# A change to a kernel

A Trainium2 kernel in raw Bass. Each change is traced through the code before it is run; then its result is given, and at the end why.

## The inputs

From the reference program:

~~~python
kernel_name = 'mk_seq_preln_d1_jaxref_r8_046dd5'
~~~

The reference program's inputs, by name, type and shape:

~~~text
L0_attn_hidden_states: float32 [8, 512, 256]
L0_attn_q_w: float32 [2048, 256]
L0_attn_q_b: float32 [2048]
L0_attn_k_w: float32 [2048, 256]
L0_attn_k_b: float32 [2048]
L0_attn_v_w: float32 [2048, 256]
L0_attn_v_b: float32 [2048]
L0_attn_a_w: float32 [16, 256]
L0_attn_a_b: float32 [16]
L0_attn_b_w: float32 [16, 256]
L0_attn_b_b: float32 [16]
L0_attn_og_w: float32 [2048, 256]
L0_attn_o_w: float32 [256, 2048]
L0_attn_o_b: float32 [256]
L0_ffn_w_fc: float32 [640, 256]
L0_ffn_w_proj: float32 [256, 640]
~~~

## The kernel

This version passes the check below. Parts that the changes do not touch are left out, as marked.

~~~python
from contextlib import ExitStack
import concourse.bass as bass
from concourse import mybir
ALU = mybir.AluOpType
ACT = mybir.ActivationFunctionType
AX_X = mybir.AxisListType.X
F32 = mybir.dt.float32
F16 = mybir.dt.float16
BF16 = mybir.dt.bfloat16
I32 = mybir.dt.int32
P = 128
TOK = 8 * 512
HID = 256
KH = HID // P
HEADS = 16
WIDE = HEADS * P
CHUNK = 64
BLK = 512
TILES = BLK // P
NBLK = TOK // BLK
NTILE = TOK // P
GROUP = 4
GW = GROUP * P
FFN = 640
KF = FFN // P
LN_CHUNK = 8
RING = 3
TBANKS = 3
UNITS = NBLK * HEADS
NORM_STEPS = 14
RSQRT_GUESS = 0x5F3759DF
LN_EPS = 1e-5
L2_EPS = 1e-12
ds = bass.ds
def low(n):
    return isinstance(n, int) and n <= 0
def build(nc, x, wq, wk, wv, wg, wo, wb, bq, bk, bv, bv_row, bb, bo, wfc, wpr, out):
    x_v = x.rearrange("(b t p) h -> b p t h", t=TILES, p=P)
    x_c = x.rearrange("(c t p) h -> c p t h", t=LN_CHUNK, p=P)
    out_v = out.rearrange("(b t p) h -> b p t h", t=TILES, p=P)
    mid = nc.dram_tensor("mid_rows", [NBLK, P, TILES * HID], F32, kind="Internal").ap()
    with ExitStack() as whole:
        def sb(name, shape, dt, ctx=whole):
            return ctx.enter_context(nc.sbuf_tensor(name, shape, dt))
        def pb(name, shape, ctx, dt=F32):
            return ctx.enter_context(nc.psum_tensor(name, shape, dt))
        def sem(name, ctx=whole):
            return ctx.enter_context(nc.semaphore(name))
# ... lines 49 to 59 left out
        bv_b = sb("bv_b", [P, WIDE], F32)
        bo_b = sb("bo_b", [P, HID], F32)
        ident = sb("ident", [P, P], F32)
# ... lines 63 to 70 left out
        QK, V, G, O, B = range(5)
        def wcol(w, part, k, start, n):
            return w[:, part, ds(k * WIDE + start, n)]
        with ExitStack() as part:
# ... lines 75 to 86 left out
            stats = sb("stats", [P, LN_CHUNK, 6], F32, part)
# ... lines 88 to 133 left out
            RAWS = [(wq, wq_s, QK), (wk, wk_s, QK), (wv, wv_s, V), (wg, wg_s, G), (wo, wo_s, O)]
            NORMS = ((0, 1), (2,), (3,), (4,))
            POOL_LOWER = (1, 2, 3, 4)
            SMALL = 4 * 16
            NWIDE = 4 * 16
            NX = NTILE // LN_CHUNK
            PAIRS = NTILE // 2
# ... lines 141 to 144 left out
            def _(sp):
                def load_x(c):
                    if c >= 2:
                        sp.wait_ge(s_xn, (c - 1) * LN_CHUNK)
                    sp.dma_start(xc[:, c % 2, :].rearrange("p (t h) -> p t h", h=HID), x_c[c]).then_inc(s_x[c % 2], 16)
                def load_raw(j):
                    if j >= RING:
                        sp.wait_ge(s_whi, j - RING + 1)
                        sp.wait_ge(s_wlo[j - RING], 1)
                    sp.dma_start(raw[:, j % RING, :], RAWS[j][0]).then_inc(s_raw[j], 16)
                load_x(0)
                for dst, src in ((wb_raw[:, :], wb), (bq_c[:, :], bq), (bk_c[:, :], bk), (bv_c[:, :], bv)):
                    sp.dma_start(dst, src).then_inc(s_small, 16)
                load_raw(0)
                load_x(1)
                load_raw(1)
                for dst, src, n in ((bb_b, bb, HEADS), (bo_b, bo, HID)):
                    sp.dma_start(dst[:, :], bass.AP(src.tensor, 0, [[0, P], [1, n]])).then_inc(s_wide, 16)
                sp.dma_start(wfc_r[:, :], wfc).then_inc(s_wide, 16)
                sp.dma_start(wpr_r, wpr).then_inc(s_wide, 16)
                load_raw(2)
                load_x(2)
                load_x(3)
                load_raw(3)
                sp.wait_ge(s_tern, 1)
                sp.dma_start(bv_b[:, :], bass.AP(bv_row.tensor, 0, [[0, P], [1, WIDE]])).then_inc(s_bv, 16)
                load_raw(4)
            @block.gpsimd
            def _(pool):
                pool.memset(ident[:, :], 0.0).then_inc(s_const, 1)
                pool.memset(mask[:, :], 1.0).then_inc(s_const, 1)
                pool.wait_ge(s_const, 2)
                pool.affine_select(out=ident[:, :], in_=ident[:, :], compare_op=ALU.not_equal, fill=1.0, base=0,
                                   pattern=[[-1, P]], channel_multiplier=1).then_inc(s_const, 1)
                pool.affine_select(out=mask[:, :], in_=mask[:, :], compare_op=ALU.is_ge, fill=0.0, base=0,
                                   pattern=[[1, P]], channel_multiplier=-1).then_inc(s_const, 1)
                pool.wait_ge(s_const, 4)
                pool.memset(mask[0:CHUNK, CHUNK:P], 0.0).then_inc(s_const, 1)
                pool.memset(ones16[:, :], 1.0).then_inc(s_const, 1)
                pool.memset(ones_bf[:, :], 1.0).then_inc(s_const, 1)
                pool.memset(ones_f[:, :], 1.0).then_inc(s_const, 1)
                for j in POOL_LOWER:
                    pool.wait_ge(s_whi, j + 1)
                    _, dst, _ = RAWS[j]
                    pool.tensor_tensor(dst[:, 1, :], raw[:, j % RING, :], dst[:, 0, :], ALU.subtract).then_inc(s_wlo[j], 1)
# ... lines 190 to 251 left out
                def link(ins):
                    chain[0] += 1
                    ins.then_inc(s_chain, 1)
                    dve.wait_ge(s_chain, chain[0])
# ... lines 256 to 389 left out
            def _(pe):
# ... lines 391 to 448 left out
                pe.wait_ge(s_bt, 1)
                pe.transpose(ps_t[0][0:1, 0:P], tiny[:, 3:4], ident[:, :]).then_inc(s_bt, 1)
                pe.wait_ge(s_bt, 3)
                pe.matmul(ps_t[1][:, 0:1], ones_f[0:1, :], tiny[0:1, 4:5], start=True, stop=True).then_inc(s_bt, 1)
        with ExitStack() as part:
# ... lines 454 to 456 left out
            k_sq = sb("k_sq", [P, 2, BLK], F32, part)
            q_sl = sb("q_sl", [P, 2, BLK], F16, part)
            k_sl = sb("k_sl", [P, 2, BLK], F16, part)
            v_f = sb("v_f", [P, 2, GW], F32, part)
            v_s = sb("v_s", [P, 2, 2 * TILES * GW], F16, part)
            gate = sb("gate", [P, 2 * TILES * GW], F32, part)
            pr_f = sb("pr_f", [P, 2, BLK], F32, part)
            pr_s = sb("pr_s", [P, 2, 2, BLK], F16, part)
            og = sb("og", [P, 2, BLK], F32, part)
            ogT = sb("ogT", [P, 2, 2, BLK], F16, part)
            rows = sb("rows", [P, TILES * HID], F32, part)
            t_n = sb("t_n", [P, 8], F32, part)
            a_n = sb("a_n", [P, 8], F32, part)
            y_n = sb("y_n", [P, 8], F32, part)
            c_k = sb("c_k", [P, 2, TILES], F32, part)
# ... lines 472 to 486 left out
            s_tr = sem("s_tr", part)
# ... lines 488 to 492 left out
            s_vhi = sem("s_vhi", part)
            s_gate = sem("s_gate", part)
            s_phi = sem("s_phi", part)
# ... lines 496 to 498 left out
            s_vf = sem("s_vf", part)
            s_newton = sem("s_newton", part)
            s_p = sem("s_p", part)
            s_og = sem("s_og", part)
            s_olo = sem("s_olo", part)
            s_mid = sem("s_mid", part)
            s_qsl = sem("s_qsl", part)
            s_ksl = sem("s_ksl", part)
            s_vlo = sem("s_vlo", part)
            s_plo = sem("s_plo", part)
            s_bias = sem("s_bias", part)
            s_rows = sem("s_rows", part)
            s_kept = sem("s_kept", part)
            PARTS = ((0, 0), (0, 1), (1, 0))
            def where(b, hg, s):
                g = NBLK_GROUPS * b + hg
                return GROUP * g + s, g
            NBLK_GROUPS = HEADS // GROUP
# ... lines 517 to 525 left out
                return b, pos, g if s >= lag else g - 1, (s - lag) % GROUP
            def walk(eng, slot, finish):
                slots = [(hg, s) for hg in range(NBLK_GROUPS) for s in range(GROUP)]
                for hg, s in slots[:GROUP]:
                    slot(0, hg, s)
                with eng.Fori(0, NBLK - 1) as b:
                    for hg, s in slots[GROUP:]:
                        slot(b, hg, s)
                    for hg, s in slots[:GROUP]:
                        slot(b + 1, hg, s)
                for hg, s in slots[GROUP:]:
                    slot(NBLK - 1, hg, s)
                for s in range(3):
                    slot(NBLK, 0, s)
                finish()
            def live(u, lag):
                return not isinstance(u, int) or 0 <= u - lag < UNITS
            block = part.enter_context(nc.Block())
            @block.tensor
            def _(pe):
# ... lines 546 to 553 left out
                def values(w, t, blk, hg):
                    if not low(w - 1):
                        pe.wait_ge(s_qlo, w - 1)
                        pe.wait_ge(s_qsq, w - 1)
                    if not low(w):
                        pe.wait_ge(s_vf, w)
                    wide_tile(ps_qv, wv_s, t, blk, hg, s_v)
# ... lines 561 to 567 left out
                def slot(b, hg, s):
# ... lines 569 to 644 left out
                    if live(u, 2):
                        pe.wait_ge(s_og, u - 1)
                        if not low(u - 2):
                            pe.wait_ge(s_olo, u - 2)
                            pe.wait_ge(s_ohi, u - 2)
                        for t in range(TILES):
                            last = pe.transpose(ps_tr[:, t * P:(t + 1) * P], og[:, par, t * P:(t + 1) * P], ident[:, :])
                        last.then_inc(s_tr, 1)
                for t in range(2):
                    values(t, t, 0, 0)
# ... lines 655 to 657 left out
            def _(act):
                def values(w, t, blk, hg):
                    at = (hg % 2) * (TILES * GW) + t * GW
                    act.wait_ge(s_vf, w + 1)
                    if not low(w - 4):
                        act.wait_ge(s_pv, w - 4)
                    act.activation(v_s[:, 0, ds(at, GW)], v_f[:, t % 2, :], ACT.Copy).then_inc(s_vhi, 1)
                    act.wait_ge(s_g, w + 1)
                    if not low(w - 4):
                        act.wait_ge(s_og, w - 4)
                    act.activation(gate[:, ds(at, GW)], ps_kg[:, :], ACT.Silu, scale=unscale[:, G:G + 1]).then_inc(s_gate, 1)
                def projection(u, par, head, done, ps, bias, dst, sq, hi, sqd):
                    if not live(u, 0):
                        return
                    act.wait_ge(done, u + 1)
                    if not low(u - 1):
                        act.wait_ge(s_score, u - 1)
                    act.activation(dst[:, par, 0, :], ps[:, :], ACT.Identity, bias=bias[:, head:head + 1]).then_inc(hi, 1)
                    if not low(u - 1):
                        act.wait_ge(s_norm, u - 1)
                    act.activation(sq[:, par, :], ps[:, :], ACT.Square, bias=bias[:, head:head + 1]).then_inc(sqd, 1)
                def slot(b, hg, s):
                    u, g = where(b, hg, s)
                    par = s % 2
                    if live(u, 3):
                        act.wait_ge(s_tr, u - 2)
                        if not low(u - 3):
                            act.wait_ge(s_acc, u - 3)
                        act.activation(ogT[:, (s - 3) % 2, 0, :], ps_tr[:, :], ACT.Copy).then_inc(s_ohi, 1)
                    projection(u, par, hg * GROUP + s, s_q, ps_qv, bq_c, q_s, q_sq, s_qhi, s_qsq)
                    if live(u, 2):
                        act.wait_ge(s_p, u - 1)
                        if not low(u - 3):
                            act.wait_ge(s_pv, u - 3)
                        act.activation(pr_s[:, par, 0, :], pr_f[:, par, :], ACT.Copy).then_inc(s_phi, 1)
                    projection(u, par, hg * GROUP + s, s_k, ps_kg, bk_c, k_s, k_sq, s_khi, s_ksq)
                    if live(u, -2):
                        values(u + 2, (s + 2) % TILES, *group_ahead(b, hg, s))
                values(0, 0, 0, 0)
                values(1, 1, 0, 0)
                walk(act, slot, lambda: None)
            @block.vector
            def _(dve):
                def values(w, t, blk, hg):
                    col = hg * GW
                    dve.wait_ge(s_v, w + 1)
                    if not low(w - 1):
                        dve.wait_ge(s_vhi, w - 1)
                        dve.wait_ge(s_vlo, w - 1)
                    dve.tensor_tensor(v_f[:, t % 2, :], ps_qv[:, :], bv_b[:, ds(col, GW)], ALU.add).then_inc(s_vf, 1)
                def newton(step, u, prev, blk, head):
                    if step == 0:
                        dve.wait_ge(s_norm, u)
                        if not low(u - 1):
                            dve.wait_ge(s_newton, NORM_STEPS * (u - 1))
                        ins = dve.tensor_scalar(t_n[:, :], ps_nm[:, 0:8], 1.0 / P, eps_sq[:, :], ALU.mult, ALU.max)
                    else:
                        dve.wait_ge(s_newton, NORM_STEPS * (u - 1) + step)
                    if step == 1:
                        ins = dve.tensor_scalar(a_n[:, :].bitcast(I32), t_n[:, :].bitcast(I32), 1, None,
# ... lines 718 to 734 left out
                    ins.then_inc(s_newton, 1)
                def output_tile(t, u, par, head):
                    at = (head // GROUP % 2) * (TILES * GW)
                    ins = dve.scalar_tensor_tensor(out=og[:, par, t * P:(t + 1) * P], in0=ps_pv[:, t * P:(t + 1) * P],
                                                   scalar=c_q[:, par, t:t + 1], in1=gate[:, ds(at + t * GW + head % GROUP * P, P)],
                                                   op0=ALU.mult, op1=ALU.mult)
                    if t == TILES - 1:
                        ins.then_inc(s_og, 1)
                def slot(b, hg, s):
# ... lines 744 to 771 left out
                    if live(u, 2):
                        _, out_head, grp, _ = back(b, hg, s, 2)
                        dve.wait_ge(s_pv, u - 1)
                        dve.wait_ge(s_gate, GROUP * grp + GROUP)
                        dve.wait_ge(s_newton, NORM_STEPS * (u - 1))
                        if not low(u - 3):
                            dve.wait_ge(s_tr, u - 3)
                    for t in range(TILES):
                        if live(u, 2):
                            output_tile(t, u, par, out_head)
                        if live(u, 1):
                            for step in range(5 + 1 * t, 5 + 1 * (t + 1)):
                                newton(step, u, prev, blk, head)
                    if live(u, 1):
                        for step in range(5 + 1 * TILES, NORM_STEPS):
                            newton(step, u, prev, blk, head)
                        dve.wait_ge(s_score, u)
                        dve.wait_ge(s_newton, NORM_STEPS * (u - 1) + 13)
                        if not low(u - 2):
                            dve.wait_ge(s_phi, u - 2)
                            dve.wait_ge(s_plo, u - 2)
                        for t in range(TILES):
                            last = dve.scalar_tensor_tensor(out=pr_f[:, prev, t * P:(t + 1) * P],
                                                            in0=ps_sc[:, t * P:(t + 1) * P], scalar=c_k[:, prev, t:t + 1],
                                                            in1=mask[:, :], op0=ALU.mult, op1=ALU.mult)
                        last.then_inc(s_p, 1)
                def rows_out(b):
                    dve.wait_ge(s_acc, HEADS * b)
                    dve.wait_ge(s_bias, b)
                    for i in range(2):
                        half = slice(i * 512, (i + 1) * 512)
                        ins = dve.scalar_tensor_tensor(out=rows[:, half], in0=ps_acc[:, half], scalar=out_unscale[:, :],
                                                       in1=rows[:, half], op0=ALU.mult, op1=ALU.add)
                    ins.then_inc(s_mid, 1)
                values(0, 0, 0, 0)
                values(1, 1, 0, 0)
                walk(dve, slot, lambda: rows_out(NBLK))
            @block.gpsimd
            def _(pool):
                def values(w, t, blk, hg):
                    at = (hg % 2) * (TILES * GW) + t * GW
                    pool.wait_ge(s_vhi, w + 1)
                    if not low(w - 4):
                        pool.wait_ge(s_pv, w - 4)
                    pool.tensor_tensor(v_s[:, 1, ds(at, GW)], v_f[:, t % 2, :], v_s[:, 0, ds(at, GW)],
                                       ALU.subtract).then_inc(s_vlo, 1)
                def slot(b, hg, s):
                    u, g = where(b, hg, s)
                    par = s % 2
                    if live(u, 0):
                        for sq, sl, ready, done in ((q_sq, q_sl, s_qsq, s_qsl), (k_sq, k_sl, s_ksq, s_ksl)):
                            pool.wait_ge(ready, u + 1)
                            if not low(u - 1):
                                pool.wait_ge(s_norm, u - 1)
                            pool.tensor_tensor(sl[:, par, :], sq[:, par, :], sq[:, par, :].bitcast(BF16)[:, 1::2],
                                               ALU.subtract).then_inc(done, 1)
                    if live(u, -2):
                        values(u + 2, (s + 2) % TILES, *group_ahead(b, hg, s))
                    if live(u, 1):
                        prev = (s - 1) % 2
                        pool.wait_ge(s_phi, u)
                        if not low(u - 2):
                            pool.wait_ge(s_pv, u - 2)
                        pool.tensor_tensor(pr_s[:, prev, 1, :], pr_f[:, prev, :], pr_s[:, prev, 0, :],
                                           ALU.subtract).then_inc(s_plo, 1)
                    if s == 0 and hg == 0 and not isinstance(b, int):
                        rows_in(b)
                def rows_in(b):
                    pool.wait_ge(s_rows, 16 * b)
                    pool.tensor_tensor(rows[:, :].rearrange("p (t h) -> p t h", h=HID),
                                       rows[:, :].rearrange("p (t h) -> p t h", h=HID),
                                       bo_b[:, :].unsqueeze(1).broadcast_to((P, TILES, HID)), ALU.add).then_inc(s_bias, 1)
                values(0, 0, 0, 0)
                values(1, 1, 0, 0)
                walk(pool, slot, lambda: rows_in(NBLK))
            @block.sync
            def _(sp):
                rows3 = rows[:, :].rearrange("p (t h) -> p t h", h=HID)
                def load(b):
                    sp.dma_start(rows3, x_v[ds(b, 1), :, :, :].rearrange("b p t h -> (b p) t h")).then_inc(s_rows, 16)
                def keep(b):
                    sp.wait_ge(s_mid, b + 1)
                    sp.dma_start(mid[ds(b, 1), :, :].rearrange("b p n -> (b p) n"), rows[:, :]).then_inc(s_kept, 16)
                    sp.wait_ge(s_kept, 16 * b + 16)
                load(0)
                with sp.Fori(0, NBLK - 1) as b:
                    keep(b)
                    load(b + 1)
                keep(NBLK - 1)
        with ExitStack() as part:
            mrows = sb("mrows", [P, 2, TILES * HID], F32, part)
            mn = sb("mn", [P, 2, TILES * HID], F32, part)
            yT = sb("yT", [P, 2, 2, KH * BLK], F16, part)
            r_f = sb("r_f", [P, KF, BLK], F32, part)
            h_f = sb("h_f", [P, 2, BLK], F32, part)
            h_s = sb("h_s", [P, 2, 2, KF * BLK], F16, part)
            res = sb("res", [P, 2, TILES * HID], F32, part)
            pause = sb("pause", [P, 1], F32, part)
            st2 = sb("st2", [P, TILES, 6], F32, part)
            mv2 = sb("mv2", [P, TILES, 2], F32, part)
            t2 = sb("t2", [P, TILES], F32, part)
            a2 = sb("a2", [P, TILES], F32, part)
            y2 = sb("y2", [P, TILES], F32, part)
            ps_y = pb("ps_y", [P, KH * BLK], part)
            ps_h = pb("ps_h", [P, 4, BLK], part)
            ps_o = pb("ps_o", [P, TILES * HID], part)
            f_rows = [sem(f"f_rows{i}", part) for i in range(2)]
            f_back = [sem(f"f_back{i}", part) for i in range(2)]
            f_out = [sem(f"f_out{i}", part) for i in range(2)]
            f_norm = sem("f_norm", part)
            f_chain = sem("f_chain", part)
            f_t = sem("f_t", part)
            f_thi = sem("f_thi", part)
            f_tlo = sem("f_tlo", part)
# ... lines 886 to 894 left out
            def gap(f, par):
                return 2 if par == 0 and f < 2 else 4
            def steps(step):
                def stages(j):
                    return dict(add=j > 1, out=j > 0, turn=j + 1 < NBLK, norm=j + 2 < NBLK)
                def run(eng):
                    for j in range(2):
                        step(j, j % 2, **stages(j))
                    with eng.Fori(1, NBLK // 2 - 1) as pair:
                        for i in range(2):
                            step(2 * pair + i, i, **stages(2))
                    for j in range(NBLK - 2, NBLK):
                        step(j, j % 2, **stages(j))
                return run
            block = part.enter_context(nc.Block())
            @block.sync
            def _(sp):
                def rows_of(b):
                    return mid[ds(b, 1), :, :].rearrange("b p n -> (b p) n")
                def load_norm(b, par):
                    if not low(b - 1):
                        sp.wait_ge(f_norm, b - 1)
                    sp.dma_start(mrows[:, par, :], rows_of(b)).then_inc(f_rows[par], 16)
                def load_back(b, par):
                    sp.dma_start(res[:, par, :], rows_of(b)).then_inc(f_back[par], 16)
                def store(b, par):
                    sp.wait_ge(f_res, b + 1)
                    sp.dma_start(out_v[ds(b, 1), :, :, :].rearrange("b p t h -> (b p) t h"),
                                 res[:, par, :].rearrange("p (t h) -> p t h", h=HID)).then_inc(f_out[par], 16)
                    sp.wait_ge(f_out[par], 16 * ((b - par) // 2 + 1))
                load_norm(0, 0)
                load_norm(1, 1)
                load_back(0, 0)
                load_back(1, 1)
                load_norm(2, 0)
                load_norm(3, 1)
                with sp.Fori(0, NBLK // 2 - 2) as pair:
                    for i in range(2):
                        load_norm(2 * pair + (i + 4), i)
                        store(2 * pair + i, i)
                        load_back(2 * pair + (i + 2), i)
                for b in range(NBLK - 4, NBLK):
                    store(b, b % 2)
                    if b + 2 < NBLK:
                        load_back(b + 2, b % 2)
            @block.tensor
            def _(pe):
                def turn_rows(b, par):
                    pe.wait_ge(f_norm, b + 1)
                    if not low(b):
                        pe.wait_ge(f_thi, b)
                        pe.wait_ge(f_tlo, b)
                    for k in range(KH):
                        for t in range(TILES):
                            last = pe.transpose(ps_y[:, k * BLK + t * P:k * BLK + (t + 1) * P],
                                                mn[:, par, t * HID + k * P:t * HID + (k + 1) * P], ident[:, :])
                    last.then_inc(f_t, 1)
                def hidden(b, par, f):
                    n = KF * b + f
# ... lines 954 to 976 left out
                                                 wpr_t[:, f * HID:(f + 1) * HID], start=(i == 0), stop=(i == 2 * KF - 1))
                                i += 1
                    last.then_inc(f_o, 1)
                def step(j, par, add, out, turn, norm):
                    for f in range(KF):
                        hidden(j, par, f)
                        if turn and f == 2:
                            turn_rows(j + 1, 1 - par)
                    if out:
                        output(j - 1, 1 - par)
# ... lines 987 to 990 left out
            def _(act):
                def upper(b, par):
                    act.wait_ge(f_t, b + 1)
                    if not low(b - 1):
                        act.wait_ge(f_h, KF * b - KF)
                    act.activation(yT[:, par, 0, :], ps_y[:, :], ACT.Copy).then_inc(f_thi, 1)
                def relu(b, par, f):
                    n = KF * b + f
                    act.wait_ge(f_h, n + 1)
                    if not low(b):
                        act.wait_ge(f_sq, n - KF + 1)
                    act.activation(r_f[:, f, :], ps_h[:, hidden_bank(f, par), :], ACT.Relu).then_inc(f_relu, 1)
                def square_hi(b, par, f):
                    act.wait_ge(f_relu, KF * b + (f + 1))
                    if f == 0 and not low(b - 1):
                        act.wait_ge(f_o, b - 1)
                    act.activation(h_s[:, par, 0, f * BLK:(f + 1) * BLK], r_f[:, f, :], ACT.Square).then_inc(f_hi, 1)
                def step(j, par, add, out, turn, norm):
                    relu(j, par, 0)
                    for f in range(1, KF):
                        relu(j, par, f)
                        square_hi(j, par, f - 1)
                        if turn and f == 2:
                            upper(j + 1, 1 - par)
                    square_hi(j, par, KF - 1)
                upper(0, 0)
                steps(step)(act)
            @block.vector
            def _(dve):
                LINKS = 13
                def stats(b, par):
                    dve.wait_ge(f_rows[par], 16 * ((b - par) // 2 + 1))
                    for t in range(TILES):
                        ins = dve.bn_stats(st2[:, t, :], mrows[:, par, t * HID:(t + 1) * HID])
                    ins.then_inc(f_chain, 1)
                def link(i, b):
                    dve.wait_ge(f_chain, (LINKS + 1) * b + (i + 1))
                    if i == 0:
                        dve.memset(pause[:, :], 0.0)
                        for t in range(TILES):
                            ins = dve.bn_aggr(mv2[:, t, :], st2[:, t, :])
                    elif i == 1:
                        ins = dve.tensor_scalar(t2[:, :], mv2[:, :, 1], LN_EPS, None, ALU.add)
                    elif i == 2:
                        ins = dve.tensor_scalar(a2[:, :].bitcast(I32), t2[:, :].bitcast(I32), 1, None, ALU.logical_shift_right)
                    elif i == 3:
                        ins = dve.tensor_scalar(y2[:, :].bitcast(I32), a2[:, :].bitcast(I32), -1, RSQRT_GUESS, ALU.mult, ALU.add)
                    elif i % 3 == 1:
                        ins = dve.scalar_tensor_tensor(out=a2[:, :], in0=y2[:, :], scalar=-0.5, in1=y2[:, :],
                                                       op0=ALU.mult, op1=ALU.mult)
                    elif i % 3 == 2:
                        ins = dve.tensor_tensor(a2[:, :], a2[:, :], t2[:, :], ALU.mult)
                    else:
                        ins = dve.scalar_tensor_tensor(out=y2[:, :], in0=a2[:, :], scalar=1.5, in1=y2[:, :],
                                                       op0=ALU.add, op1=ALU.mult)
                    ins.then_inc(f_chain, 1)
                def links(first, last, b):
                    for i in range(first, last):
                        link(i, b)
                def apply(b, par):
                    dve.wait_ge(f_chain, (LINKS + 1) * b + (LINKS + 1))
                    if not low(b - 1):
                        dve.wait_ge(f_t, b - 1)
                    for t in range(TILES):
                        ins = dve.tensor_scalar(mn[:, par, t * HID:(t + 1) * HID], mrows[:, par, t * HID:(t + 1) * HID],
                                                mv2[:, t, 0:1], y2[:, t:t + 1], ALU.subtract, ALU.mult)
                    ins.then_inc(f_norm, 1)
                def lower(b, par, k):
                    dve.wait_ge(f_thi, b + 1)
                    at = slice(k * BLK, (k + 1) * BLK)
                    ins = dve.tensor_tensor(yT[:, par, 1, at], ps_y[:, at], yT[:, par, 0, at], ALU.subtract)
                    if k == KH - 1:
                        ins.then_inc(f_tlo, 1)
# ... lines 1064 to 1069 left out
                def result(b, par, i):
                    if i == 0:
                        dve.wait_ge(f_o, b + 1)
                        dve.wait_ge(f_back[par], 16 * ((b - par) // 2 + 1))
                    half = slice(i * 512, (i + 1) * 512)
                    ins = dve.scalar_tensor_tensor(out=res[:, par, half], in0=ps_o[:, half], scalar=ffn_unscale[:, :],
                                                   in1=res[:, par, half], op0=ALU.mult, op1=ALU.add)
                    if i == 1:
                        ins.then_inc(f_res, 1)
                def step(j, par, add, out, turn, norm):
                    if norm:
                        stats(j + 2, par)
                    for i in range(2):
                        if norm:
                            link(i, j + 2)
                        if add:
                            result(j - 2, par, i)
                    for f in range(KF):
                        if norm:
                            link(2 + f, j + 2)
                        square(j, par, f)
                        if turn and f < KH:
                            lower(j + 1, 1 - par, f)
                    if norm:
                        links(2 + KF, LINKS, j + 2)
                        apply(j + 2, par)
                for b in range(2):
                    stats(b, b)
                    links(0, LINKS, b)
                    apply(b, b)
                    if b == 0:
                        lower(0, 0, 0)
                        lower(0, 0, 1)
                steps(step)(dve)
                for b in (NBLK - 2, NBLK - 1):
                    for i in range(2):
                        result(b, b % 2, i)
            @block.gpsimd
            def _(pool):
                def step(j, par, add, out, turn, norm):
                    if not low(j - 1):
                        pool.wait_ge(f_o, j - 1)
                    for f in range(KF):
                        at = slice(f * BLK, (f + 1) * BLK)
                        pool.wait_ge(f_sq, KF * j + (f + 1))
                        pool.wait_ge(f_hi, KF * j + (f + 1))
                        pool.tensor_tensor(h_s[:, par, 1, at], h_f[:, (f + par) % 2, :], h_s[:, par, 0, at],
                                           ALU.subtract).then_inc(f_lo, 1)
                steps(step)(pool)
def kernel(L0_attn_hidden_states, L0_attn_q_w, L0_attn_q_b, L0_attn_k_w, L0_attn_k_b, L0_attn_v_w, L0_attn_v_b,
# ... lines 1120 to 1140 left out
    aps = {n: nc.dram_tensor(f"in_{n}", a.shape, mybir.dt.from_np(a.dtype), kind="ExternalInput").ap()
           for n, a in arrays.items()}
    aps["out"] = nc.dram_tensor("out_rows", (TOK, HID), F32, kind="ExternalOutput").ap()
# ... lines 1144 to 1147 left out
~~~

## The check

Each version is built for the chip and then run in the instruction-level simulator with its race detector on. The run must end, and the outputs must be finite and agree with the reference within bounds. A version can fail by a data race, a semaphore race, a deadlock, NaN or inf, wrong values, a read of memory that it has not written, or a refusal by the build. The simulator fills memory that was never written with NaN and refuses most reads of bytes that still belong to an earlier tile. The race detector takes semaphore waits and drains, with what follows from them, as order. Queue order serves between TensorE's matmuls and transposes, except in the row-tile case below; on another engine it does not order a compute instruction's write after an earlier compute instruction's read, whatever the distance. It also counts as data races, when nothing orders them, two engines on one PSUM bank and 32-partition quadrant, reads included; two matmuls from different row tiles of one tiling mode into one bank and quadrant; and two Pool instructions in which different Q7 cores both read or both write the same 16 partitions, the cores being counted from each operand's start partition. A wait on an engine's compute instruction covers its earlier compute instructions. Most reads of SBUF or PSUM bytes last written under another tensor's name are refused, padding included.

## Change 1, to the kernel above

~~~diff
--- before.py
+++ after.py
@@ -39,6 +39,7 @@
     x_c = x.rearrange("(c t p) h -> c p t h", t=LN_CHUNK, p=P)
     out_v = out.rearrange("(b t p) h -> b p t h", t=TILES, p=P)
     mid = nc.dram_tensor("mid_rows", [NBLK, P, TILES * HID], F32, kind="Internal").ap()
+    mid_norm = nc.dram_tensor("mid_norm", [NBLK, P, TILES * HID], F32, kind="Internal").ap()
     with ExitStack() as whole:
         def sb(name, shape, dt, ctx=whole):
             return ctx.enter_context(nc.sbuf_tensor(name, shape, dt))
@@ -457,14 +458,21 @@
             k_sq = sb("k_sq", [P, 2, BLK], F32, part)
             q_sl = sb("q_sl", [P, 2, BLK], F16, part)
             k_sl = sb("k_sl", [P, 2, BLK], F16, part)
-            v_f = sb("v_f", [P, 2, GW], F32, part)
+            v_f = sb("v_f", [P, GW], F32, part)
             v_s = sb("v_s", [P, 2, 2 * TILES * GW], F16, part)
             gate = sb("gate", [P, 2 * TILES * GW], F32, part)
-            pr_f = sb("pr_f", [P, 2, BLK], F32, part)
+            pr_f = sb("pr_f", [P, BLK], F32, part)
             pr_s = sb("pr_s", [P, 2, 2, BLK], F16, part)
-            og = sb("og", [P, 2, BLK], F32, part)
+            og = sb("og", [P, BLK], F32, part)
             ogT = sb("ogT", [P, 2, 2, BLK], F16, part)
             rows = sb("rows", [P, TILES * HID], F32, part)
+            normed = sb("normed", [P, TILES * HID], F32, part)
+            st2 = sb("st2", [P, TILES, 6], F32, part)
+            mv2 = sb("mv2", [P, TILES, 2], F32, part)
+            t2 = sb("t2", [P, TILES], F32, part)
+            a2 = sb("a2", [P, TILES], F32, part)
+            y2 = sb("y2", [P, TILES], F32, part)
+            pause = sb("pause", [P, 1], F32, part)
             t_n = sb("t_n", [P, 8], F32, part)
             a_n = sb("a_n", [P, 8], F32, part)
             y_n = sb("y_n", [P, 8], F32, part)
@@ -502,6 +510,7 @@
             s_og = sem("s_og", part)
             s_olo = sem("s_olo", part)
             s_mid = sem("s_mid", part)
+            s_ln2 = sem("s_ln2", part)
             s_qsl = sem("s_qsl", part)
             s_ksl = sem("s_ksl", part)
             s_vlo = sem("s_vlo", part)
@@ -509,7 +518,10 @@
             s_bias = sem("s_bias", part)
             s_rows = sem("s_rows", part)
             s_kept = sem("s_kept", part)
+            s_nkept = sem("s_nkept", part)
             PARTS = ((0, 0), (0, 1), (1, 0))
+            STATS, LINKS = TILES, 13
+            LN2_STEPS = STATS + LINKS + TILES
             def where(b, hg, s):
                 g = NBLK_GROUPS * b + hg
                 return GROUP * g + s, g
@@ -526,9 +538,11 @@
                 return b, pos, g if s >= lag else g - 1, (s - lag) % GROUP
             def walk(eng, slot, finish):
                 slots = [(hg, s) for hg in range(NBLK_GROUPS) for s in range(GROUP)]
+                for hg, s in slots:
+                    slot(0, hg, s)
                 for hg, s in slots[:GROUP]:
-                    slot(0, hg, s)
-                with eng.Fori(0, NBLK - 1) as b:
+                    slot(1, hg, s)
+                with eng.Fori(1, NBLK - 1) as b:
                     for hg, s in slots[GROUP:]:
                         slot(b, hg, s)
                     for hg, s in slots[:GROUP]:
@@ -648,7 +662,7 @@
                             pe.wait_ge(s_olo, u - 2)
                             pe.wait_ge(s_ohi, u - 2)
                         for t in range(TILES):
-                            last = pe.transpose(ps_tr[:, t * P:(t + 1) * P], og[:, par, t * P:(t + 1) * P], ident[:, :])
+                            last = pe.transpose(ps_tr[:, t * P:(t + 1) * P], og[:, t * P:(t + 1) * P], ident[:, :])
                         last.then_inc(s_tr, 1)
                 for t in range(2):
                     values(t, t, 0, 0)
@@ -661,7 +675,7 @@
                     act.wait_ge(s_vf, w + 1)
                     if not low(w - 4):
                         act.wait_ge(s_pv, w - 4)
-                    act.activation(v_s[:, 0, ds(at, GW)], v_f[:, t % 2, :], ACT.Copy).then_inc(s_vhi, 1)
+                    act.activation(v_s[:, 0, ds(at, GW)], v_f[:, :], ACT.Copy).then_inc(s_vhi, 1)
                     act.wait_ge(s_g, w + 1)
                     if not low(w - 4):
                         act.wait_ge(s_og, w - 4)
@@ -689,7 +703,7 @@
                         act.wait_ge(s_p, u - 1)
                         if not low(u - 3):
                             act.wait_ge(s_pv, u - 3)
-                        act.activation(pr_s[:, par, 0, :], pr_f[:, par, :], ACT.Copy).then_inc(s_phi, 1)
+                        act.activation(pr_s[:, par, 0, :], pr_f[:, :], ACT.Copy).then_inc(s_phi, 1)
                     projection(u, par, hg * GROUP + s, s_k, ps_kg, bk_c, k_s, k_sq, s_khi, s_ksq)
                     if live(u, -2):
                         values(u + 2, (s + 2) % TILES, *group_ahead(b, hg, s))
@@ -701,10 +715,10 @@
                 def values(w, t, blk, hg):
                     col = hg * GW
                     dve.wait_ge(s_v, w + 1)
-                    if not low(w - 1):
-                        dve.wait_ge(s_vhi, w - 1)
-                        dve.wait_ge(s_vlo, w - 1)
-                    dve.tensor_tensor(v_f[:, t % 2, :], ps_qv[:, :], bv_b[:, ds(col, GW)], ALU.add).then_inc(s_vf, 1)
+                    if not low(w):
+                        dve.wait_ge(s_vhi, w)
+                        dve.wait_ge(s_vlo, w)
+                    dve.tensor_tensor(v_f[:, :], ps_qv[:, :], bv_b[:, ds(col, GW)], ALU.add).then_inc(s_vf, 1)
                 def newton(step, u, prev, blk, head):
                     if step == 0:
                         dve.wait_ge(s_norm, u)
@@ -735,7 +749,7 @@
                     ins.then_inc(s_newton, 1)
                 def output_tile(t, u, par, head):
                     at = (head // GROUP % 2) * (TILES * GW)
-                    ins = dve.scalar_tensor_tensor(out=og[:, par, t * P:(t + 1) * P], in0=ps_pv[:, t * P:(t + 1) * P],
+                    ins = dve.scalar_tensor_tensor(out=og[:, t * P:(t + 1) * P], in0=ps_pv[:, t * P:(t + 1) * P],
                                                    scalar=c_q[:, par, t:t + 1], in1=gate[:, ds(at + t * GW + head % GROUP * P, P)],
                                                    op0=ALU.mult, op1=ALU.mult)
                     if t == TILES - 1:
@@ -774,8 +788,8 @@
                         dve.wait_ge(s_pv, u - 1)
                         dve.wait_ge(s_gate, GROUP * grp + GROUP)
                         dve.wait_ge(s_newton, NORM_STEPS * (u - 1))
-                        if not low(u - 3):
-                            dve.wait_ge(s_tr, u - 3)
+                        if not low(u - 2):
+                            dve.wait_ge(s_tr, u - 2)
                     for t in range(TILES):
                         if live(u, 2):
                             output_tile(t, u, par, out_head)
@@ -783,18 +797,58 @@
                             for step in range(5 + 1 * t, 5 + 1 * (t + 1)):
                                 newton(step, u, prev, blk, head)
                     if live(u, 1):
-                        for step in range(5 + 1 * TILES, NORM_STEPS):
+                        fill = []
+                        if not (isinstance(b, int) and (b == 0 or b == NBLK)):
+                            fill = LN2_AT.get(GROUP * hg + s, ())
+                        for i, step in enumerate(range(5 + TILES, NORM_STEPS)):
                             newton(step, u, prev, blk, head)
+                            if i < len(fill):
+                                ln2(fill[i], b - 1)
                         dve.wait_ge(s_score, u)
                         dve.wait_ge(s_newton, NORM_STEPS * (u - 1) + 13)
-                        if not low(u - 2):
-                            dve.wait_ge(s_phi, u - 2)
-                            dve.wait_ge(s_plo, u - 2)
+                        if not low(u - 1):
+                            dve.wait_ge(s_phi, u - 1)
+                            dve.wait_ge(s_plo, u - 1)
                         for t in range(TILES):
-                            last = dve.scalar_tensor_tensor(out=pr_f[:, prev, t * P:(t + 1) * P],
+                            last = dve.scalar_tensor_tensor(out=pr_f[:, t * P:(t + 1) * P],
                                                             in0=ps_sc[:, t * P:(t + 1) * P], scalar=c_k[:, prev, t:t + 1],
                                                             in1=mask[:, :], op0=ALU.mult, op1=ALU.mult)
                         last.then_inc(s_p, 1)
+                LN2_AT = {GROUP + i // 3: range(i, min(i + 3, LN2_STEPS)) for i in range(0, LN2_STEPS, 3)}
+                def ln2(step, m):
+                    i = step - STATS
+                    if i >= 0:
+                        dve.wait_ge(s_ln2, LN2_STEPS * m + min(step, STATS + LINKS))
+                    if i < 0:
+                        ins = dve.bn_stats(st2[:, step, :], rows[:, step * HID:(step + 1) * HID])
+                    elif i == 0:
+                        dve.memset(pause[:, :], 0.0)
+                        for t in range(TILES):
+                            ins = dve.bn_aggr(mv2[:, t, :], st2[:, t, :])
+                    elif i == 1:
+                        ins = dve.tensor_scalar(t2[:, :], mv2[:, :, 1], LN_EPS, None, ALU.add)
+                    elif i == 2:
+                        ins = dve.tensor_scalar(a2[:, :].bitcast(I32), t2[:, :].bitcast(I32), 1, None, ALU.logical_shift_right)
+                    elif i == 3:
+                        ins = dve.tensor_scalar(y2[:, :].bitcast(I32), a2[:, :].bitcast(I32), -1, RSQRT_GUESS, ALU.mult, ALU.add)
+                    elif i < LINKS and i % 3 == 1:
+                        ins = dve.scalar_tensor_tensor(out=a2[:, :], in0=y2[:, :], scalar=-0.5, in1=y2[:, :],
+                                                       op0=ALU.mult, op1=ALU.mult)
+                    elif i < LINKS and i % 3 == 2:
+                        ins = dve.tensor_tensor(a2[:, :], a2[:, :], t2[:, :], ALU.mult)
+                    elif i < LINKS:
+                        ins = dve.scalar_tensor_tensor(out=y2[:, :], in0=a2[:, :], scalar=1.5, in1=y2[:, :],
+                                                       op0=ALU.add, op1=ALU.mult)
+                    else:
+                        t = i - LINKS
+                        ins = dve.tensor_scalar(normed[:, t * HID:(t + 1) * HID], rows[:, t * HID:(t + 1) * HID],
+                                                mv2[:, t, 0:1], y2[:, t:t + 1], ALU.subtract, ALU.mult)
+                    ins.then_inc(s_ln2, 1)
+                def finish():
+                    rows_out(NBLK)
+                    dve.wait_ge(s_mid, NBLK)
+                    for step in range(LN2_STEPS):
+                        ln2(step, NBLK - 1)
                 def rows_out(b):
                     dve.wait_ge(s_acc, HEADS * b)
                     dve.wait_ge(s_bias, b)
@@ -805,7 +859,7 @@
                     ins.then_inc(s_mid, 1)
                 values(0, 0, 0, 0)
                 values(1, 1, 0, 0)
-                walk(dve, slot, lambda: rows_out(NBLK))
+                walk(dve, slot, finish)
             @block.gpsimd
             def _(pool):
                 def values(w, t, blk, hg):
@@ -813,7 +867,7 @@
                     pool.wait_ge(s_vhi, w + 1)
                     if not low(w - 4):
                         pool.wait_ge(s_pv, w - 4)
-                    pool.tensor_tensor(v_s[:, 1, ds(at, GW)], v_f[:, t % 2, :], v_s[:, 0, ds(at, GW)],
+                    pool.tensor_tensor(v_s[:, 1, ds(at, GW)], v_f[:, :], v_s[:, 0, ds(at, GW)],
                                        ALU.subtract).then_inc(s_vlo, 1)
                 def slot(b, hg, s):
                     u, g = where(b, hg, s)
@@ -832,9 +886,9 @@
                         pool.wait_ge(s_phi, u)
                         if not low(u - 2):
                             pool.wait_ge(s_pv, u - 2)
-                        pool.tensor_tensor(pr_s[:, prev, 1, :], pr_f[:, prev, :], pr_s[:, prev, 0, :],
+                        pool.tensor_tensor(pr_s[:, prev, 1, :], pr_f[:, :], pr_s[:, prev, 0, :],
                                            ALU.subtract).then_inc(s_plo, 1)
-                    if s == 0 and hg == 0 and not isinstance(b, int):
+                    if s == 0 and hg == 0 and not low(b) and live(u, 0):
                         rows_in(b)
                 def rows_in(b):
                     pool.wait_ge(s_rows, 16 * b)
@@ -852,34 +906,28 @@
                 def keep(b):
                     sp.wait_ge(s_mid, b + 1)
                     sp.dma_start(mid[ds(b, 1), :, :].rearrange("b p n -> (b p) n"), rows[:, :]).then_inc(s_kept, 16)
+                    sp.wait_ge(s_ln2, LN2_STEPS * b + LN2_STEPS)
+                    sp.dma_start(mid_norm[ds(b, 1), :, :].rearrange("b p n -> (b p) n"), normed[:, :]).then_inc(s_nkept, 16)
                     sp.wait_ge(s_kept, 16 * b + 16)
+                    sp.wait_ge(s_nkept, 16 * b + 16)
                 load(0)
                 with sp.Fori(0, NBLK - 1) as b:
                     keep(b)
                     load(b + 1)
                 keep(NBLK - 1)
         with ExitStack() as part:
-            mrows = sb("mrows", [P, 2, TILES * HID], F32, part)
             mn = sb("mn", [P, 2, TILES * HID], F32, part)
             yT = sb("yT", [P, 2, 2, KH * BLK], F16, part)
             r_f = sb("r_f", [P, KF, BLK], F32, part)
             h_f = sb("h_f", [P, 2, BLK], F32, part)
             h_s = sb("h_s", [P, 2, 2, KF * BLK], F16, part)
             res = sb("res", [P, 2, TILES * HID], F32, part)
-            pause = sb("pause", [P, 1], F32, part)
-            st2 = sb("st2", [P, TILES, 6], F32, part)
-            mv2 = sb("mv2", [P, TILES, 2], F32, part)
-            t2 = sb("t2", [P, TILES], F32, part)
-            a2 = sb("a2", [P, TILES], F32, part)
-            y2 = sb("y2", [P, TILES], F32, part)
             ps_y = pb("ps_y", [P, KH * BLK], part)
             ps_h = pb("ps_h", [P, 4, BLK], part)
             ps_o = pb("ps_o", [P, TILES * HID], part)
             f_rows = [sem(f"f_rows{i}", part) for i in range(2)]
             f_back = [sem(f"f_back{i}", part) for i in range(2)]
             f_out = [sem(f"f_out{i}", part) for i in range(2)]
-            f_norm = sem("f_norm", part)
-            f_chain = sem("f_chain", part)
             f_t = sem("f_t", part)
             f_thi = sem("f_thi", part)
             f_tlo = sem("f_tlo", part)
@@ -896,7 +944,7 @@
                 return 2 if par == 0 and f < 2 else 4
             def steps(step):
                 def stages(j):
-                    return dict(add=j > 1, out=j > 0, turn=j + 1 < NBLK, norm=j + 2 < NBLK)
+                    return dict(add=j > 1, out=j > 0, turn=j + 1 < NBLK)
                 def run(eng):
                     for j in range(2):
                         step(j, j % 2, **stages(j))
@@ -909,14 +957,12 @@
             block = part.enter_context(nc.Block())
             @block.sync
             def _(sp):
-                def rows_of(b):
-                    return mid[ds(b, 1), :, :].rearrange("b p n -> (b p) n")
                 def load_norm(b, par):
                     if not low(b - 1):
-                        sp.wait_ge(f_norm, b - 1)
-                    sp.dma_start(mrows[:, par, :], rows_of(b)).then_inc(f_rows[par], 16)
+                        sp.wait_ge(f_t, b - 1)
+                    sp.dma_start(mn[:, par, :], mid_norm[ds(b, 1), :, :].rearrange("b p n -> (b p) n")).then_inc(f_rows[par], 16)
                 def load_back(b, par):
-                    sp.dma_start(res[:, par, :], rows_of(b)).then_inc(f_back[par], 16)
+                    sp.dma_start(res[:, par, :], mid[ds(b, 1), :, :].rearrange("b p n -> (b p) n")).then_inc(f_back[par], 16)
                 def store(b, par):
                     sp.wait_ge(f_res, b + 1)
                     sp.dma_start(out_v[ds(b, 1), :, :, :].rearrange("b p t h -> (b p) t h"),
@@ -940,7 +986,7 @@
             @block.tensor
             def _(pe):
                 def turn_rows(b, par):
-                    pe.wait_ge(f_norm, b + 1)
+                    pe.wait_ge(f_rows[par], 16 * ((b - par) // 2 + 1))
                     if not low(b):
                         pe.wait_ge(f_thi, b)
                         pe.wait_ge(f_tlo, b)
@@ -977,7 +1023,7 @@
                                                  wpr_t[:, f * HID:(f + 1) * HID], start=(i == 0), stop=(i == 2 * KF - 1))
                                 i += 1
                     last.then_inc(f_o, 1)
-                def step(j, par, add, out, turn, norm):
+                def step(j, par, add, out, turn):
                     for f in range(KF):
                         hidden(j, par, f)
                         if turn and f == 2:
@@ -1005,7 +1051,7 @@
                     if f == 0 and not low(b - 1):
                         act.wait_ge(f_o, b - 1)
                     act.activation(h_s[:, par, 0, f * BLK:(f + 1) * BLK], r_f[:, f, :], ACT.Square).then_inc(f_hi, 1)
-                def step(j, par, add, out, turn, norm):
+                def step(j, par, add, out, turn):
                     relu(j, par, 0)
                     for f in range(1, KF):
                         relu(j, par, f)
@@ -1017,44 +1063,6 @@
                 steps(step)(act)
             @block.vector
             def _(dve):
-                LINKS = 13
-                def stats(b, par):
-                    dve.wait_ge(f_rows[par], 16 * ((b - par) // 2 + 1))
-                    for t in range(TILES):
-                        ins = dve.bn_stats(st2[:, t, :], mrows[:, par, t * HID:(t + 1) * HID])
-                    ins.then_inc(f_chain, 1)
-                def link(i, b):
-                    dve.wait_ge(f_chain, (LINKS + 1) * b + (i + 1))
-                    if i == 0:
-                        dve.memset(pause[:, :], 0.0)
-                        for t in range(TILES):
-                            ins = dve.bn_aggr(mv2[:, t, :], st2[:, t, :])
-                    elif i == 1:
-                        ins = dve.tensor_scalar(t2[:, :], mv2[:, :, 1], LN_EPS, None, ALU.add)
-                    elif i == 2:
-                        ins = dve.tensor_scalar(a2[:, :].bitcast(I32), t2[:, :].bitcast(I32), 1, None, ALU.logical_shift_right)
-                    elif i == 3:
-                        ins = dve.tensor_scalar(y2[:, :].bitcast(I32), a2[:, :].bitcast(I32), -1, RSQRT_GUESS, ALU.mult, ALU.add)
-                    elif i % 3 == 1:
-                        ins = dve.scalar_tensor_tensor(out=a2[:, :], in0=y2[:, :], scalar=-0.5, in1=y2[:, :],
-                                                       op0=ALU.mult, op1=ALU.mult)
-                    elif i % 3 == 2:
-                        ins = dve.tensor_tensor(a2[:, :], a2[:, :], t2[:, :], ALU.mult)
-                    else:
-                        ins = dve.scalar_tensor_tensor(out=y2[:, :], in0=a2[:, :], scalar=1.5, in1=y2[:, :],
-                                                       op0=ALU.add, op1=ALU.mult)
-                    ins.then_inc(f_chain, 1)
-                def links(first, last, b):
-                    for i in range(first, last):
-                        link(i, b)
-                def apply(b, par):
-                    dve.wait_ge(f_chain, (LINKS + 1) * b + (LINKS + 1))
-                    if not low(b - 1):
-                        dve.wait_ge(f_t, b - 1)
-                    for t in range(TILES):
-                        ins = dve.tensor_scalar(mn[:, par, t * HID:(t + 1) * HID], mrows[:, par, t * HID:(t + 1) * HID],
-                                                mv2[:, t, 0:1], y2[:, t:t + 1], ALU.subtract, ALU.mult)
-                    ins.then_inc(f_norm, 1)
                 def lower(b, par, k):
                     dve.wait_ge(f_thi, b + 1)
                     at = slice(k * BLK, (k + 1) * BLK)
@@ -1076,37 +1084,23 @@
                                                    in1=res[:, par, half], op0=ALU.mult, op1=ALU.add)
                     if i == 1:
                         ins.then_inc(f_res, 1)
-                def step(j, par, add, out, turn, norm):
-                    if norm:
-                        stats(j + 2, par)
-                    for i in range(2):
-                        if norm:
-                            link(i, j + 2)
-                        if add:
+                def step(j, par, add, out, turn):
+                    if add:
+                        for i in range(2):
                             result(j - 2, par, i)
                     for f in range(KF):
-                        if norm:
-                            link(2 + f, j + 2)
                         square(j, par, f)
                         if turn and f < KH:
                             lower(j + 1, 1 - par, f)
-                    if norm:
-                        links(2 + KF, LINKS, j + 2)
-                        apply(j + 2, par)
-                for b in range(2):
-                    stats(b, b)
-                    links(0, LINKS, b)
-                    apply(b, b)
-                    if b == 0:
-                        lower(0, 0, 0)
-                        lower(0, 0, 1)
+                for k in range(KH):
+                    lower(0, 0, k)
                 steps(step)(dve)
                 for b in (NBLK - 2, NBLK - 1):
                     for i in range(2):
                         result(b, b % 2, i)
             @block.gpsimd
             def _(pool):
-                def step(j, par, add, out, turn, norm):
+                def step(j, par, add, out, turn):
                     if not low(j - 1):
                         pool.wait_ge(f_o, j - 1)
                     for f in range(KF):
~~~

### Trace

1. The hunks, in order.
- `mid_norm`: a second internal DRAM tensor.
- Phase-two allocations: `v_f`, `pr_f` and `og` lose one of two slots; `normed`, `st2`, `mv2`, `t2`, `a2`, `y2`, `pause` appear.
- Semaphores `s_ln2`, `s_nkept`; constants STATS=4, LINKS=13, LN2_STEPS=21.
- `walk`: block 0 and the first four slots of block 1 unrolled; Fori runs from 1.
- PE, ACT, DVE and Pool accesses of the three buffers are re-indexed; three DVE wait groups are raised by one.
- DVE: `ln2` steps placed among the newton steps; `finish`.
- Pool: the guard on `rows_in`.
- SP: `keep` stores `normed` too.
- Phase three: the second layernorm on DVE is removed, `load_norm` fills `mn` directly, and `turn_rows` waits on `f_rows`.

2. `v_f`. DVE value w now waits `s_vhi, w` and `s_vlo, w`. ACT and Pool read value w-1 and increment these to w, so both reads precede the overwrite. For w=1, counts of 1 come from value 0. Is there a new cycle at slot u, w=u+2? ACT's value u+1 is in its slot u-1. PE's value u+2 already waits `s_qsq, w - 1` = u+1, an ACT increment from slot u, later than that. Pool's value u+1 in slot u-1 waits `s_qsq`/`s_ksq` at u, `s_norm` at u-2, and `s_vhi`; the preceding Pool slot ends on `s_phi, u-2`, met by ACT slot u-1. No printed wait there needs DVE slot u.

3. `pr_f`. DVE slot u writes unit u-1 after `s_phi, u - 1` and `s_plo, u - 1`, the two reads of unit u-2. Could waiting there block? ACT slot u makes the upper copy after `s_p, u - 1`, set in DVE slot u-1; Pool then makes the lower one. DVE slot u already waits `s_pv, u - 1` for the output of unit u-2, whose operand is that very `pr_s`. At u=1 both waits are skipped, and no earlier write exists. The slot is safe.

4. `og`. DVE slot u writes unit u-2 after `s_tr, u - 2`, so unit u-3 has been transposed. Those transposes end PE slot u-1, and their inputs are `s_og, u - 2` from DVE slot u-1 plus `s_olo`/`s_ohi` at u-3. First trip: u=2 has `low(0)` and skips; u=3 waits for 1, incremented in PE slot 2. PE would not be waiting for the new `og` before those transposes.

5. `walk`. Block 0 runs slots 0-15, block 1 slots 0-3; Fori b=1..6 runs slots 4-15 of b and 0-3 of b+1; then slots 4-15 of 7 and three slots of 8. Every slot occurs once. Pool's `rows_in` guard admits integer b=1, all symbolic b+1 (2..7), and rejects 0; for 8, u=128 fails `live(u, 0)`, and `finish` calls `rows_in(8)`. Eight calls, as needed. The call of `rows_out` from DVE's `slot`, and its condition for integer b=1, are in left-out lines (`slot`); no finding can be taken from them.

6. `ln2` counts. `LN2_AT` covers slots 4..10 with three steps each: 7*3=21. The carrying loop is `range(9, 14)`, five trips, so three fit. Block b=1 does m=0, b=6 does m=5, integer 7 does m=6, `finish` does m=7. The first condition excludes b=0, so m=-1 never occurs. Waits: step 4 waits 21m+4, step 16 waits 21m+16, steps 17-20 wait 21m+17. All increments are from DVE in sequence, so each wait names one state.

7. The `bn_stats` steps have no wait of their own. Is the read of `rows` after `rows_out` ordered? The Trainium skill's VectorE page says that the drain does not make a same-engine read after write safe. Just before step 0, `newton(9)` waits `s_newton` for newton 8 of the same slot; a wait on a DVE instruction covers earlier ones, so a `rows_out` in the preceding slots is covered. `finish` adds `dve.wait_ge(s_mid, NBLK)`. The same newton waits cover reuse of `st2`, `mv2`, `a2`, `y2` and `pause` from m-1. Within m, each link waits for its predecessor, and i=12 leaves the last `y2` for the applies.

8. `normed` overwrite: DVE has no `s_nkept` wait. Can ln2(m) overwrite while the store of m-1 reads? `rows_out(m+1)` waits `s_bias, m+1`; Pool's `rows_in(m+1)` waits `s_rows` 16(m+1); load(m) is issued only after SP waited `s_nkept` 16m. The chain reaches DVE before the write. Trip m=1: load(1) follows keep(0) with `s_nkept` 16. Closed.

9. `rows` reuse: load(b+1) follows `s_ln2` 21b+21 and `s_kept`, so stats, applies and the residual store have all finished. For liveness, load(b+1) feeds rows_in(b+2), and ln2(b) runs in block b+1 slots 4-10, before rows_out(b+2). The last trip waits 168 = 8*21, supplied by `finish`, which waits only on work preceding keep(7).

10. Space and operands: three buffers shrink by 2 KiB each, `normed` adds 4 KiB, the small tensors add under 200 bytes; the phase shrinks. All new VectorE operands are fp32 or int32 views in SBUF starting at partition 0, so the different-quadrant hang on that page does not arise. SBUF holds every DMA side; none touches PSUM.

11. Phase three `mn`. `turn_rows(b)` waits `f_rows[par]` at 16*((b-par)//2+1); b=0 and 1 wait 16, b=2 waits 32. `load_norm(b)` waits `f_t, b - 1`, which means that block b-2 was transposed out of the same slot. The DMA page of the Trainium skill warns about two DMAs sharing a semaphore; here load b+2 cannot start before PE has passed its wait for b. `mid_norm` bytes were all written, since keep(7) waits `s_nkept` 128.

12. SP liveness: load_norm(2) needs f_t 1, load_norm(3) needs 2 from step 0. Pair 0: load_norm(4) needs 3 (step 1), store(0) comes in step 2, load_norm(5) needs 4 (step 2). Pair 1: load_norm(6) needs 5 (step 3), store(2) in step 4, load_norm(7) needs 6 (step 4) for a use in step 6. No load is behind its own consumer.

13. Removed DVE waits: `f_chain` and `f_norm` ordered only removed layernorm work. `lower` still waits `f_thi`, with ACT having waited `f_h`; `result` still waits `f_o` and `f_back`. All four `step` functions drop `norm` and `stages` matches. `square` is left out, and its text is unaltered.

14. Weighing: the riskiest new access is the write of `normed` without its own wait, closed by `s_bias`, `s_rows` and SP's `sp.wait_ge(s_nkept, 16 * b + 16)`. The remaining uncertainty is the unprinted `rows_out` call under integer b=1. The printed lines show no fault, so the forecast is a pass.

Verdict before the run: it passes the check (chance of passing: 80 in 100).

### Result

The version passed the check.

## Why change 1 passed

A near version deadlocked:

~~~text
DeadlockException: Deadlock detected!
simulate(): machine quiescent with 7 timeline(s) still parked — deadlock:
  Core 0: DVE waits for PL, PL waits for ACT, ACT waits for DVE.
  The program has branches, so an instruction said to be still to come may never run.
  Core 0: DVE is stuck at I-8607 (TensorScalarPtr, kernel.py:857): s_bias (Sem168) is 0 and must be >= 1. PL I-11640 (TensorTensor, kernel.py:895) would add 1, but comes 131 instructions after I-11395, where PL is stuck; 1 more instruction would add to it.
[cut]
~~~

From that version to this one:

~~~diff
--- before.py
+++ after.py
@@ -889,5 +889,5 @@
                         pool.tensor_tensor(pr_s[:, prev, 1, :], pr_f[:, :], pr_s[:, prev, 0, :],
                                            ALU.subtract).then_inc(s_plo, 1)
-                    if s == 0 and hg == 0 and not isinstance(b, int):
+                    if s == 0 and hg == 0 and not low(b) and live(u, 0):
                         rows_in(b)
                 def rows_in(b):
~~~

The place where it could most easily have broken is the guard on `rows_in` in Pool's `slot`. Change 1 makes `walk` run the first four slots of block 1 with a plain integer, `slot(1, hg, s)`, where they used to run inside the Fori as `b + 1`. The old guard, `not isinstance(b, int)`, would therefore skip `rows_in` for block 1. The line `if s == 0 and hg == 0 and not low(b) and live(u, 0):` admits integer 1, admits the symbolic `b + 1`, rejects 0, and rejects 8 because u is 128. With the `finish` call this makes eight calls.

The near version differs only in that guard. Its message has DVE stuck at a `TensorScalarPtr` with `s_bias` at 0, needing 1. This is the first `rows_out`: by the hunk headers line 857 is its `scalar_tensor_tensor`, which stands behind `dve.wait_ge(s_bias, b)`. Pool's next increment comes 131 instructions after the point where Pool itself is stuck, so it is too late: Pool waits for ACT and ACT for DVE, which closes the cycle.

The deciding rule comes from the code: each `s_bias` count that DVE waits for needs its Pool increment before Pool reaches a wait that can be met only after DVE has passed that one. The message confirms the failure.

On a chip. No chip run of this version is shown, and a pass in the simulator leaves that open.

The trace in hindsight. The forecast was right. Step 5 decided it: it enumerates the slots and tests the guard for 0, integer 1, symbolic values and 8, giving eight calls. No step that the forecast rests on is false, but two statements are. Step 13 says that `f_norm` ordered only removed layernorm work, yet SP's `load_norm` and PE's `turn_rows` waited for it and both remain; `f_t` and `f_rows` take its place there, as step 11 shows. Step 10 says that SBUF holds every DMA side, yet one side of each of these copies is `mid` or `mid_norm` in DRAM. Step 5 rested in part on the left-out `slot`, where DVE's call of `rows_out` and its condition stand; the pass settles that doubt, which step 14 repeats, for the simulator. The recounts hold: 7*3=21 `ln2` steps, five carrying trips in `range(9, 14)`, 168 = 8*21 for the last `s_ln2` wait, and `s_nkept` at 128 after keep(7). Step 14 ranks the `normed` overwrite as riskiest; its chain through `s_bias` and `s_rows` itself depends on the guard of step 5.

To carry over. When an iteration is peeled out of a loop, check every guard that tells iterations apart by whether the index is a Python integer, and recount the semaphore increments behind it on each engine.
